# A change to a kernel

A Trainium2 kernel in raw Bass. Each change is traced through the code before it is run; then its result is given, and at the end why.

## The kernel

This version passes the check below. Parts that the changes do not touch are left out, as marked.

~~~python
from collections import namedtuple
from contextlib import ExitStack
import concourse.bass as bass
from concourse import mybir
ALU = mybir.AluOpType
ACT = mybir.ActivationFunctionType
AX_X = mybir.AxisListType.X
F32 = mybir.dt.float32
F32R = mybir.dt.float32r
F16 = mybir.dt.float16
I32 = mybir.dt.int32
U16 = mybir.dt.uint16
N = 625
NT = 5
NP = N // NT
NPC = NP + 1
NC = NT * NPC
BANK = 512
PART = (NC // 4 * 2 + 2, NC - NC // 4 * 2 - 2)
LEFT = BANK - PART[0]
# ... lines 21 to 27 left out
UNIT = 3
UNIT_COLS = UNIT * SLOT
# ... lines 30 to 34 left out
def semaphores(nc, tag, ctx):
# ... lines 36 to 40 left out
    def sem(name):
        made.append(nc.alloc_semaphore(f"{tag}_{name}"))
        return made[-1]
# ... lines 44 to 49 left out
def row_statistics(v, stats, x, k):
    half = x.shape[2] // 2
    for i in range(2):
        last = v.bn_stats(stats[:, k, i, :], x[:, k, i * half:(i + 1) * half])
# ... lines 54 to 60 left out
    v.reciprocal(rstd[:, at], var[:, at]).then_inc(inverted, 1)
    dve.wait_ge(rooted, count)
    newton_rsqrt(v, then, rstd[:, at], var[:, at], tmp[:, at])
def fetch_rows(engine, source, h, k, loaded):
# ... lines 65 to 76 stand in the diff
    constants_ready = sem("load_constants_ready")
    @block.sync
    def _(sp):
        sp.wait_ge(units_left, 3)
        sp.wait_ge(all_added, 1)
        for k in (1, 3, 4):
            fetch_rows(sp, source, h, k, loaded)
    @block.gpsimd
    def _(pool):
        pool.wait_ge(units_left, 3)
# ... lines 87 to 92 left out
    @block.scalar
    def _(act):
        def copy_counts(k):
            ins = nc.scalar.copy(a[:, k, :], adj_all[:, k, :])
            if k < NT - 1:
                ins.then_inc(a_parts, 1)
            else:
                ins.then_inc(a_ready, 1)
        nc.scalar.preload_act_table(ACT.Sqrt)
        act.wait_ge(units_left, 3)
        for k in range(NT - 1):
            copy_counts(k)
        act.wait_ge(all_added, 1)
        for k in (0, 2):
# ... lines 107 to 119 stand in the diff
    return split, constants_ready
RING = 4
COPIES = 2
def layer_buffers(nc, tag, ctx, wide, dim, relations):
    fc = wide // 128
    made = {}
    def sb(name, shape, dt):
        made[name] = ctx.enter_context(nc.sbuf_tensor(f"{tag}_{name}", shape, dt))
# ... lines 128 to 135 left out
    sb("w_raw", [128, RING, wide], F32)
    sb("w_hi", [128, fc, wide], F32R)
    sb("w_lo", [128, fc, wide], F32R)
    sb("bias_rows", [NP, 2, dim], F32)
# ... lines 140 to 146 left out
    made["ps_g"] = ctx.enter_context(nc.psum_tensor(f"{tag}_ps_g", [128, 2, 2 * BANK], F32))
    made["ps_o"] = ctx.enter_context(nc.psum_tensor(f"{tag}_ps_o", [128, 2, 2, BANK], F32))
    return made
GROUPS = ((0, 1), (2,), (3,), (4,))
Weights = namedtuple("Weights", "source fc width first before used done order")
HOT = 35
Gcn = namedtuple("Gcn", "w bias bias_rows scale_next bias_loaded g_summed g_hi_ready g_ready o_summed o_taken inverted "
                        "rooted rows_ready hi_ready rows_split")
# ... lines 155 to 161 stand in the diff
    h_hi, h_lo = parts
    g_hi, g_lo, ps_g, ps_o, w_raw, w_hi, w_lo, a_raw, ones, part, inv_cols, inv_rows = (
        buffers[name] for name in ("g_hi", "g_lo", "ps_g", "ps_o", "w_raw", "w_hi", "w_lo", "a_raw", "ones", "part",
                                   "inv_cols", "inv_rows"))
    stats, moments, var, rstd, tmp, shift = (buffers[name] for name in ("stats", "moments", "var", "rstd", "tmp", "shift"))
    bias_rows, bias_cols = buffers["bias_rows"], buffers["bias_cols"]
    kinds = d["L2_gnn_w_rel1"].shape[0]
    rows_loaded, constants_ready = loaded
    w_loaded = [sem(f"w_loaded{s}") for s in range(RING)]
    w_hi_ready = sem("w_hi_ready")
    w_ready = sem("w_ready")
# ... lines 173 to 187 left out
    def weights(source, done, value, last_first=False):
        fc, width = source.shape[0] // 128, source.shape[1]
        before = steps[-1] if steps else None
        steps.append(Weights(source, fc, width, before.first + before.fc if before else 0, before,
                             before.used + before.fc - 1 if before else 0, (done, value),
# ... lines 193 to 202 left out
    def rgcn(number, slot=None):
# ... lines 204 to 211 left out
        kind_steps, root = [], None
        for r in range(kinds):
            kind_steps.append(weights(by_kind[r], p_summed, (r + 1) * NT, number == 1))
            if r == 0 and not to_rows:
                root = weights(by_root, e_summed, by_root.shape[1] // 128, number == 1)
        if to_rows:
            root = weights(by_root, o_summed, NT)
        ends = named(tag, "bias_loaded inverted rooted rows_ready hi_ready rows_split") if to_rows else [None] * 6
        return Rgcn(kind_steps, root, d[f"L2_gnn_b{number}"], by_root.shape[1], number, turned, g_hi_ready, g_ready, p_summed,
                    y_hi_ready, y_ready, e_summed, *others, o_summed, o_taken, ends[0],
                    bias_rows[:, slot] if to_rows else None, *ends[1:])
    l0b = gcn("l0b", "L0_gnn_W_gcn", "L0_gnn_b_gcn", 0, dinv)
    l1a = gcn("l1a", "L1_gnn_W1", "L1_gnn_b1", 1, dinv, "inverted rooted")
# ... lines 225 to 234 left out
    emb_parts = [g_lo[:, dim // 128, i * HOT:(i + 1) * HOT] for i in range(2)]
    typed = w_lo[0:HOT, dim // 128, :]
    def typed_number(w):
        return (l21.w[0], l21.root, *l21.w[1:]).index(w)
    def typed_bank(w):
        return ps_g[0:HOT, (0, 1, 0, 1)[typed_number(w)], :].rearrange("p (a c) -> p a c", a=2)[:, :, 0:w.width // 2]
    def out_rows(i, width):
        return ps_o[0:NP, i % 2, :, 0:width // 2]
    def parts_of(k):
        return (slice(0, 256), slice(256, dim)) if k == NT - 1 else (slice(0, dim),)
# ... lines 245 to 248 left out
    def gcn_bank(f):
        return ps_o[:, 1].rearrange("p a c -> p (a c)") if f == 2 else ps_g[:, 1 if f in (1, 4) else 0, :]
# ... lines 251 to 263 left out
    @block.sync
    def _(sp):
        def load_w(w):
            for i, f in enumerate(w.order):
                n = w.first + i
                if n >= RING:
                    sp.wait_ge(w_ready, n - RING + 1)
                sp.dma_start(w_raw[:, n % RING, 0:w.width], w.source[f * 128:(f + 1) * 128, :])\
                    .then_inc(w_loaded[n % RING], 16)
        def load_bias(layer):
            sp.dma_start(layer.bias_rows, layer.bias.unsqueeze(0).broadcast_to([NP, dim])).then_inc(layer.bias_loaded, 16)
        def load_counts(layer, r):
            n = copies(layer, r)
            if n > 2:
                sp.wait_ge(a_ready, n - 1)
# ... lines 279 to 323 left out
    def _(act):
        def w_high(w, f):
# ... lines 326 to 331 left out
            elif before is not None and f == before.order[-1]:
                act.wait_ge(*before.done)
            nc.scalar.copy(w_hi[:, f, 0:w.width], w_raw[:, n % RING, 0:w.width]).then_inc(w_hi_ready, 1)
        def typed_rows_high(w):
            act.wait_ge(typed_summed, typed_number(w) + 1)
            nc.scalar.copy(in_halves(typed[:, 0:w.width]), typed_bank(w)).then_inc(typed_high, 1)
        def summed_high(layer):
            for f in range(layer.w.fc):
                w_high(layer.w, f)
                act.wait_ge(layer.g_summed, f + 1)
                nc.scalar.copy(g_hi[:, f, :], gcn_chunk(f)).then_inc(layer.g_hi_ready, 1)
# ... lines 343 to 354 left out
        def turned_high(layer, k):
            act.wait_ge(layer.turned, k + 1)
            fc = layer.w[0].fc
            nc.scalar.copy(tile_columns(g_hi, k, fc), turned_tile(k, fc)).then_inc(layer.g_hi_ready, 1)
        def product_high(layer, r, k):
            act.wait_ge(layer.p_summed, r * NT + k + 1)
            bank = k + 1 if layer is l21 and r == 0 else k
            nc.scalar.copy(in_halves(h_hi[:, k, 0:layer.width]), out_rows(bank, layer.width)).then_inc(layer.y_hi_ready, 1)
        def take_counts(layer, r, done, value):
            act.wait_ge(a_loaded, 16 * (copies(layer, r) - 1))
            act.wait_ge(done, value)
            nc.scalar.copy(a[:], a_raw[:]).then_inc(a_ready, 1)
# ... lines 367 to 413 left out
        for k in range(NT):
            act.wait_ge(l1a.rows_ready, k + 1)
            for cols in parts_of(k):
                nc.scalar.copy(h_hi[:, k, cols], h[:, k, cols]).then_inc(l1a.hi_ready, 1)
# ... lines 418 to 437 left out
        nc.scalar.copy(a[:], adj_all[:]).then_inc(a_ready, 1)
# ... lines 439 to 441 left out
    def _(dve):
# ... lines 443 to 448 left out
        def w_low(w, f):
# ... lines 450 to 452 left out
            v.tensor_tensor(w_lo[:, f, 0:w.width], w_raw[:, n % RING, 0:w.width], w_hi[:, f, 0:w.width].bitcast(F32),
                            ALU.subtract).then_inc(w_ready, 1)
# ... lines 455 to 470 left out
        def normalise(layer, i, scale_next, relu):
# ... lines 472 to 482 left out
            if relu:
                for k in group:
                    v.tensor_scalar(h[:, k, 0:dim], h[:, k, 0:dim], 0.0, None, ALU.max).then_inc(layer.rows_ready, 1)
# ... lines 486 to 630 left out
        for layer, to in ((l21, l22), (l22, l23)):
# ... lines 632 to 645 left out
        for k in range(NT):
            dve.wait_ge(l23.o_summed, k + 1)
            rows = in_halves(h[:, k, 0:dim])
            v.tensor_tensor(rows, out_rows(k, dim), rows, ALU.add).then_inc(l23.o_taken, 1)
# ... lines 650 to 659 left out
    def _(pe):
        t = nc.tensor
        def edge_sums(f, tiles, to, wait_rows):
            for k in tiles:
                wait_rows(f, k)
                for i, rows in enumerate((h_hi, h_lo)):
                    for p in range(2):
                        at, cols = (LEFT, slice(0, PART[0])) if p == 0 else (BANK, slice(PART[0], NC))
# ... lines 668 to 679 left out
        def typed_rows(w):
            half = w.width // 2
            n = typed_number(w)
            pe.wait_ge(w_ready, w.first + 1)
# ... lines 684 to 690 left out
        def products(w, k, i, summed, g_ready=None):
            half = w.width // 2
# ... lines 693 to 695 left out
            for f in order:
                if k == 0:
# ... lines 698 to 701 left out
                    else:
                        pe.wait_ge(w_ready, w.first + w.order.index(f) + 1)
# ... lines 704 to 707 left out
                for n, (g, part_of_w) in enumerate(terms):
                    for a_half in range(2):
                        mm = t.matmul(ps_o[0:NP, i % 2, a_half, 0:half], g, part_of_w[:, a_half * half:(a_half + 1) * half],
# ... lines 711 to 714 left out
        def gcn_sums(layer, copy, before):
            pe.wait_ge(a_ready, copy)
# ... lines 717 to 732 left out
        def turn(k):
# ... lines 734 to 736 left out
            for f in range(l21.w[0].fc):
                mm = t.transpose(ps_g[:, k % 2, f * 128:f * 128 + NP], h[:, k, f * 128:(f + 1) * 128], ident[0:NP, 0:NP])
# ... lines 739 to 756 left out
        def counts(r):
            pe.wait_ge(a_ready, copies(l21, r))
# ... lines 759 to 762 left out
            for k in range(NT):
                for p in range(2):
                    at, cols = (LEFT, slice(0, PART[0])) if p == 0 else (BANK, slice(PART[0], NC))
                    mm = t.matmul(ps_g[:, 1, at:at + PART[p]], ones[:], a[:, k, cols], start=(k == 0), stop=(k == NT - 1))
            mm.then_inc(l21.counted, 1)
        def root_columns(layer):
            w = layer.root
# ... lines 770 to 773 left out
            for n in range(w.width // 128):
# ... lines 775 to 779 left out
                for f in order:
                    if n == 0 and by_type and f == w.fc - 1:
                        pe.wait_ge(typed_ready, typed_number(w) + 1)
                    elif n == 0:
                        pe.wait_ge(w_ready, w.first + w.order.index(f) + 1)
# ... lines 785 to 789 left out
                    for i, (part_of_w, g) in enumerate(terms):
                        for p in range(2):
                            at, cols = (LEFT, slice(0, PART[0])) if p == 0 else (BANK, slice(PART[0], NC))
                            mm = t.matmul(ps_g[:, n % 2, at:at + PART[p]], part_of_w, g[:, cols],
# ... lines 794 to 797 left out
        def kind_columns(layer, r):
            pe.wait_ge(a_ready, copies(layer, r))
# ... lines 800 to 809 left out
        def kind_rows(r):
            half = dim // 2
            def node_sums(i, tiles):
                for k in tiles:
                    if i == 0:
                        pe.wait_ge(l23.y_ready, r * NT + k + 1)
                    for rows in (h_hi, h_lo):
                        for a_half in range(2):
                            mm = t.matmul(ps_g[0:NP, i % 2, a_half * BANK:a_half * BANK + half],
                                          a[:, k, column(i):column(i) + NP], rows[:, k, a_half * half:(a_half + 1) * half],
                                          start=(k == 0 and rows is h_hi), stop=(k == NT - 1 and rows is h_lo))
                return mm
            pe.wait_ge(a_ready, copies(l23, r))
# ... lines 823 to 825 left out
                node_sums(i, range(NT - 1))
            for i in range(2):
                node_sums(i, (NT - 1,)).then_inc(l23.e_summed, 1)
# ... lines 829 to 838 stand in the diff
            elif f == 0:
                pe.wait_ge(a_ready, 1)
        for k in range(NT):
            pe.wait_ge(rows_loaded, k + 1)
# ... lines 843 to 870 left out
        for k in range(NT):
            if k >= 2:
                pe.wait_ge(l23.o_taken, k - 1)
            products(l23.root, k, k, l23.o_summed)
# ... lines 875 to 880 left out
WARM = 16
WARM_ROWS = 32
def by_runs(rows, run):
# ... lines 884 to 890 stand in the diff
    tiles = UNIT * units
    chunk = 17
    group = tiles // 6
# ... lines 894 to 903 left out
    with ExitStack() as ctx:
        def sb(name, shape, dt):
            return ctx.enter_context(nc.sbuf_tensor(f"{tag}_{name}", shape, dt))
        sem = semaphores(nc, tag, ctx)
# ... lines 908 to 939 left out
        ends = sb("ends", [types, 1], F32)
# ... lines 941 to 949 left out
        slot_flat = w_raw[:].rearrange("p f o -> p (f o)").bitcast(F16)[:, 0:2 * 2 * SLOT * chunk]
# ... lines 951 to 960 left out
        count_rows = sb("count_rows", [units, N], F16)
# ... lines 962 to 985 left out
        rstd = sb("rstd", [NP, NT], F32)
        tmp = sb("tmp", [NP, NT], F32)
        shift = sb("shift", [NP, NT], F32)
# ... lines 989 to 995 stand in the diff
        ps_rank = bank[0:EP, 0:rank_banks, 0:per * EC]
        ps_tile = bank[0:EC, sums_bank, 0:2 * types].rearrange("p (k a) -> p k a", a=2)
        ps_total = bank[0:types, small_bank, 0:2]
# ... lines 999 to 1018 left out
        root_loaded = sem("root_loaded")
# ... lines 1020 to 1069 left out
        root_g_ready = sem("root_g_ready")
# ... lines 1071 to 1080 left out
        block = ctx.enter_context(nc.Block())
        @block.sync
        def _(sp):
# ... lines 1084 to 1088 left out
            sp.dma_start(root_w[:], w_root.rearrange("(f p) o -> p f o", p=128)).then_inc(root_loaded, 16)
# ... lines 1090 to 1095 left out
            sp.dma_start(sums, bias.unsqueeze(0).broadcast_to([N, width])).then_inc(bias_stored, 16)
            sp.wait_ge(nodes_used, tiles // group)
            for f in range(fc):
                sp.dma_start(w_raw[:, f, :], w_first[f * 128:(f + 1) * 128, :]).then_inc(first_loaded, 16)
            sp.wait_ge(spare_stored, 16)
            sp.wait_ge(first_loaded, 16 * fc)
        @block.gpsimd
        def _(pool):
# ... lines 1104 to 1123 left out
            g.memset(ident[:], 0.0).then_inc(consts_ready, 1)
# ... lines 1125 to 1128 left out
            count_up(spare[:], [[SLOT, UNIT]], base=N + 1, channel=1)
            count_up(node_rows[:], [[NP, NT]], channel=1)
            pool.wait_ge(consts_ready, 17)
            keep(ident[:], ALU.not_equal, [[1, SLOT]], 1.0)
            pool.wait_ge(sources_ready, 1)
            pool.wait_ge(rows_stored, 32)
            for j in range(UNIT):
# ... lines 1136 to 1141 stand in the diff
                g.indirect_dma_start(out=sums, in_=h[:, d, 0:width], in_offset=None, compute_op=ALU.add,
                                     out_offset=bass.IndirectOffsetOnAxis(ap=node_rows[:, d:d + 1], axis=0))\
                    .then_inc(root_added, 16)
        @block.scalar
        def _(act):
# ... lines 1147 to 1150 left out
            s.copy(key_iota, iota[0:EP, 0:types].unsqueeze(2).broadcast_to([EP, types, EC])).then_inc(key_iota_ready, 1)
            act.wait_ge(consts_ready, 10)
            s.copy(earlier_keys, earlier[:].unsqueeze(1).broadcast_to([EC, types, EC])).then_inc(earlier_ready, 1)
# ... lines 1154 to 1164 left out
            s.copy(ident16[:], ident[:]).then_inc(iotas_ready, 1)
# ... lines 1166 to 1168 left out
                    .then_inc(normal, 1)
            act.wait_ge(loads_taken, 1)
            s.copy(loads_by[:], loads[:].unsqueeze(3).broadcast_to([EP, 2, EC, SLOT_RUN])).then_inc(loads_by_ready, 1)
# ... lines 1172 to 1178 stand in the diff
            def take(n):
                act.wait_ge(o_summed, n + 1)
                s.copy(h[:, n // 2, n % 2 * half:(n % 2 + 1) * half], bank[0:NP, 4 + n % 2, 0:half]).then_inc(o_taken, 1)
            take(0)
            mid = SLOT // 2
            s.copy(rank_iotas[:, 0:mid, :],
                   rank_iota[0:NP, 0:mid].unsqueeze(2).broadcast_to([NP, mid, part_units])).then_inc(rank_iota_ready, 1)
            take(1)
            s.copy(rank_iotas[:, mid:SLOT, :],
                   rank_iota[0:NP, mid:SLOT].unsqueeze(2).broadcast_to([NP, mid, part_units])).then_inc(rank_iota_ready, 1)
            take(2)
            for k in range(NT):
                s.copy(third_iota[:, k], iota[0:NP, 0:UNIT].unsqueeze(2).broadcast_to([NP, UNIT, units]))
            s.copy(node_number[:], node_col[:].unsqueeze(2).broadcast_to([NP, NT, units])).then_inc(rank_iota_ready, 1)
# ... lines 1193 to 1195 left out
            s.copy(count_rows[:, 0:4 * NP], bank[0:units, 0, 0:4 * NP])
            s.copy(count_rows[:, 4 * NP:N], bank[0:units, 1, 0:NP]).then_inc(count_rows_ready, 1)
            act.wait_ge(deg_inverted, 1)
            s.activation(dinv[:], dinv[:], ACT.Sqrt).then_inc(deg_rooted, 1)
# ... lines 1200 to 1206 stand in the diff
            v = nc.vector
            chain = [0]
            def then(ins):
# ... lines 1210 to 1237 left out
            then(v.tensor_copy(ends[:], ps_end[:, 0:1]))
            then(v.tensor_tensor(base[:], ends[:], lots[:, 0:1], ALU.subtract))
            dve.wait_ge(diagonal_ready, 1)
            v.tensor_scalar(bases, diagonal_keys, base[:, 0:1], float(lot_slots), ALU.mult, ALU.mult).then_inc(bases_ready, 1)
            then(v.tensor_copy(plan[0:1, 3, 0:1], ps_lots[0:1, 0:1]))
            then(v.tensor_scalar(plan[0:1, 3, 1:2], ps_lots[0:1, 0:1], -3.0, None, ALU.add))
            then(v.tensor_scalar(plan[0:1, 3, 2:3], ps_lots[0:1, 0:1], -1.0, None, ALU.add))
            v.tensor_scalar(behind[:], iota[0:types, 0:units], ends[:, 0:1], None, ALU.is_ge).then_inc(behind_ready, 1)
# ... lines 1246 to 1254 left out
            for b0, b1 in ((0, 3), (3, rank_banks - 1), (rank_banks - 1, rank_banks)):
# ... lines 1256 to 1259 left out
                cols = (k1 - k0) * EC // (b1 - b0)
                def banked(a):
                    return a.rearrange("p (b c) -> p b c", b=b1 - b0)
                then(v.tensor_tensor(banked(place[:, k0 * EC:k1 * EC]), ps_rank[:, b0:b1, 0:cols],
# ... lines 1264 to 1300 left out
            v.tensor_copy(plan[0:1, 0, 0:units], type_row[0:1, :])
# ... lines 1302 to 1305 left out
            v.tensor_scalar(src_index[:], ps_slot[:, 0, 0:tiles], -1.0, 0.0, ALU.add, ALU.max).then_inc(sources_ready, 1)
# ... lines 1307 to 1310 left out
            v.tensor_scalar(slot_dst[:, 0:tiles], ps_dst, 0.5, None, ALU.max)
# ... lines 1312 to 1346 left out
            then(v.tensor_copy(plan[0:1, 1, 0:units], third[:]))
            then(v.tensor_tensor_scan(flags[:], third[:], zeros[:].broadcast_to([1, units]), 0.0, ALU.add, ALU.add))
            then(v.tensor_copy(plan[0:1, 2, 0:units], flags[:]))
# ... lines 1350 to 1352 left out
            v.reciprocal(dinv[:], deg[:]).then_inc(deg_inverted, 1)
# ... lines 1354 to 1361 left out
            newton_rsqrt(v, then, dinv[:], deg[:], deg_tmp[:])
# ... lines 1363 to 1390 left out
            v.tensor_copy(list_now[:], ps_first)
            then(v.scalar_tensor_tensor(row_none, row_list, 0.0, spare[:].unsqueeze(1).broadcast_to([SLOT, units, UNIT]),
                                        ALU.is_equal, ALU.mult))
            then(v.scalar_tensor_tensor(row_index[:].rearrange("p (u t) -> p u t", t=UNIT), row_none, -1.0, row_list,
# ... lines 1395 to 1397 left out
            for j in range(UNIT):
                v.tensor_scalar(pick[:, j, :], list_now[:], slot_dst[:, j:j + 1], None, ALU.is_equal)
            for j in range(UNIT):
                dve.wait_ge(first_split, j + 1)
                v.tensor_tensor(e_lo[:, j, :], e_raw[:, j, :], e_hi[:, j, :].bitcast(F32), ALU.subtract)
        @block.tensor
        def _(pe):
# ... lines 1405 to 1409 left out
            def turn(f):
                if f == 0:
                    pe.wait_ge(normal, NT)
                if f >= 2:
                    pe.wait_ge(root_g_ready, f - 1)
                for d in range(NT):
                    mm = t.transpose(ps_turned(f, d), h[:, d, f * 128:(f + 1) * 128], ident[0:NP, 0:NP])
                mm.then_inc(turned, 1)
            done = [0]
            def root(count):
                for i in range(done[0], done[0] + count):
                    n, f = i // fc, i % fc
                    cols = slice(n % 2 * half, (n % 2 + 1) * half)
                    out = bank[0:NP, 4 + n % 2, 0:half]
                    if i == 0:
                        pe.wait_ge(root_loaded, 16)
# ... lines 1426 to 1433 stand in the diff
            def slots(n):
                pe.wait_ge(chunk_ready, n + 1)
                for c in range(chunk):
# ... lines 1437 to 1496 left out
            root(6)
            for n in range(EC // chunk):
                slots(n)
                root(4 if n < EC // chunk - 1 else 6)
            for n in range(tiles // group):
                counts(n)
                root(1 if n == 2 else 0)
# ... lines 1504 to 1517 left out
            pe.wait_ge(root_g_ready, fc)
# ... lines 1519 to 1522 left out
            root(5)
# ... lines 1524 to 1528 left out
            root(5)
# ... lines 1530 to 1532 left out
            pe.wait_ge(list_ready, 1)
            flat = row_list.rearrange("p u t -> p (u t)")
            t.transpose(ps_list[:, 0, :], flat[:, 0:SLOT], ident[:])
            t.transpose(ps_list[0:tiles - SLOT, 1, :], flat[:, SLOT:tiles], ident[:]).then_inc(list_turned, 1)
# ... lines 1537 to 1543 stand in the diff
COLUMNS = 17
# ... lines 1545 to 1551 stand in the diff
    keys = second.kinds * NT * 2
    tiles2 = LOTS * keys
    room = LOTS * SLOT
    passes_max = (E + room - 1) // room
# ... lines 1556 to 1559 left out
    with ExitStack() as ctx:
        def sb(name, shape, dt):
            return ctx.enter_context(nc.sbuf_tensor(f"{tag}_{name}", shape, dt))
        all_added, units_left, counts_stored = ends
# ... lines 1564 to 1570 left out
        bank = ctx.enter_context(nc.psum_tensor(f"{tag}_ps", [SLOT, 8, BANK], F32))
# ... lines 1572 to 1604 left out
        again_rows = column_rows(again_slot[:], e_raw[:].rearrange("p j f -> p (j f)").bitcast(F16))
# ... lines 1606 to 1613 left out
        before = sb("before", [EP, keys], F32)
        most = sb("most", [1, 1], F32)
        pos_i = sb("pos_i", [EP, EC], I32)
        hi_i = sb("hi_i", [EP, EC], I32)
        lo_i = sb("lo_i", [EP, EC], I32)
        type_i = sb("type_i", [NP, NT], I32)
# ... lines 1620 to 1625 stand in the diff
        index_ready = sem("index_ready")
        gathered = [sem(f"gathered{j}") for j in range(UNIT)]
        scattered = [sem(f"scattered{j}") for j in range(UNIT)]
# ... lines 1629 to 1632 left out
        w_ready = sem("w_ready")
# ... lines 1634 to 1657 left out
        def count(eng):
            return eng.value_load(plan[0:1, 3, 0:1], min_val=1, max_val=units - 1)
        def last_unit(eng):
            return eng.value_load(plan[0:1, 3, 2:3], min_val=lead_units + key_units + 1, max_val=units - 2)
# ... lines 1662 to 1675 left out
        def kinds_again(eng):
            return eng.value_load(passes[0:1, 3:4], min_val=1, max_val=second.kinds)
# ... lines 1678 to 1681 left out
        def has_third(eng, u):
            return eng.value_load(plan[0:1, 1, bass.ds(u, 1)], min_val=0, max_val=1)
# ... lines 1684 to 1697 left out
        @block.sync
        def _(sp):
            def load(u, first):
                kind = sp.value_load(plan[0:1, 0, bass.ds(u, 1)], min_val=0, max_val=w_rel.shape[0] - 1)
                if first:
                    sp.sem_inc(list_loaded, 16)
                else:
                    sp.wait_ge(picked, u)
                    sp.dma_start(list_now[:], targets[bass.ds(u, 1), :].broadcast_to([SLOT, UNIT_COLS]))\
                        .then_inc(list_loaded, 16)
                for f in range(fc):
# ... lines 1709 to 1711 left out
                    sp.wait_ge(w_ready, fc * u - fc + f + 1)
                    sp.dma_start(w_raw[:, f, :], w_rel[bass.ds(kind, 1), f * 128:(f + 1) * 128, :].rearrange("a f o -> f (a o)"))\
# ... lines 1714 to 1718 left out
            for i, a in enumerate((second.src, second.dst, second.etype)):
                sp.dma_start(raw[:, i, :], a.rearrange("(p c) -> p c", p=EP)).then_inc(edges_loaded, 16)
            with nc.allow_non_contiguous_dma(reason="five node types per partition"):
                sp.dma_start(type_i[:], second.node_types.rearrange("(k p) -> p k", p=NP)).then_inc(types_loaded, 16)
            end = count(sp)
# ... lines 1724 to 1729 stand in the diff
                again_keys = keys_again(sp)
                with sp.Fori(0, kinds_again(sp)) as kind:
                    with sp.Fori(0, tiles_again(sp)) as m:
# ... lines 1733 to 1739 left out
        @block.gpsimd
        def _(pool):
# ... lines 1742 to 1744 left out
            def gather(u, n):
                nc.gpsimd.tensor_copy(src_now[:], src_index[:, bass.ds(UNIT * u, UNIT)]).then_inc(index_ready, 1)
                wait(index_ready, n)
                for j in range(UNIT):
                    nc.gpsimd.indirect_dma_start(out=e_raw[:, j, :], out_offset=None, in_=rows,
                                                 in_offset=bass.IndirectOffsetOnAxis(ap=src_now[:, j:j + 1], axis=0))\
                        .then_inc(gathered[j], 16)
            def scatter(u, n, third):
                nc.gpsimd.tensor_copy(row_now[:], row_index[:, bass.ds(UNIT * u, UNIT)]).then_inc(index_ready, 1)
# ... lines 1754 to 1768 left out
            def thirds_to(u):
                return pool.value_load(plan[0:1, 2, bass.ds(u, 1)], min_val=0, max_val=units)
# ... lines 1771 to 1777 left out
            for d in (NT - 2, NT - 1):
                nc.gpsimd.indirect_dma_start(out=sums, in_=second.h[:, d, 0:width], in_offset=None, compute_op=ALU.add,
                                             out_offset=bass.IndirectOffsetOnAxis(ap=node_rows[:, d:d + 1], axis=0))\
                    .then_inc(root_added, 16)
# ... lines 1782 to 1792 left out
            pool.wait_ge(root_added, 16 * NT)
            scatter(0, 4, has_third(pool, 0))
            rest = pool.value_load(plan[0:1, 3, 1:2], min_val=0, max_val=units - 4)
# ... lines 1796 to 1802 left out
            rest = pool.value_load(plan[0:1, 3, 1:2], min_val=0, max_val=units - 4)
# ... lines 1804 to 1810 left out
        @block.scalar
        def _(act):
            nc.scalar.preload_act_table(ACT.Copy)
            def split_e(u, j):
                act.wait_ge(gathered[j], 16 * u)
                nc.scalar.copy(e_hi[:, j, :], e_raw[:, j, :]).then_inc(e_hi_ready, 1)
            def split_w(u, f):
                act.wait_ge(w_loaded[f], 16 * u + 16)
                nc.scalar.copy(w_hi[:, f, :], w_raw[:, f, :]).then_inc(w_hi_ready, 1)
            def copy_key(k):
                act.wait_ge(key_counted, k + 3)
                nc.scalar.copy(cnt[:, bass.ds(k, 1), :].rearrange("p a c -> p (a c)"), ps_b[0:NP, 0:HALF])\
                    .then_inc(key_copied, 1)
            def one_unit(u, key_pair=None, more=True):
                third = has_third(act, u)
                def split_g(tiles):
                    per = per_bank(tiles)
                    for f in range(0, fc, per):
                        act.wait_ge(g_summed, fc * u + f + per)
                        nc.scalar.copy(g_hi[:, f:f + per, 0:tiles * SLOT], sums_in_bank(f // per, tiles)).then_inc(g_hi_ready, per)
# ... lines 1831 to 1857 left out
            nc.scalar.copy(node_iotas[:], node_iota[:, 0:NP].unsqueeze(2).broadcast_to([SLOT, NP, LOTS])).then_inc(iotas_ready, 1)
# ... lines 1859 to 1863 left out
            nc.scalar.dma_start(second.adj.rearrange("k a p c -> p (k a) c"), cnt).then_inc(adj_stored, 16)
# ... lines 1865 to 1867 left out
            act.wait_ge(y_ready, 2 * last_unit(act) + 4)
            act.sem_inc(units_left, 1)
        @block.vector
        def _(dve):
# ... lines 1872 to 1877 left out
            ends = running[:, :, EC - 1]
# ... lines 1879 to 1895 left out
            def running_counts():
# ... lines 1897 to 1899 left out
                v.tensor_tensor(part_cnt[:, 1:keys], ends[:, 1:keys], ends[:, 0:keys - 1], ALU.subtract).then_inc(counted, 1)
# ... lines 1901 to 1995 left out
            def split_w(u, f):
                dve.wait_ge(w_hi_ready, fc * u + f + 1)
                v.tensor_tensor(w_lo[:, f, :], w_raw[:, f, :], w_hi[:, f, :].bitcast(F32), ALU.subtract)\
                    .then_inc(w_ready, 1)
# ... lines 2000 to 2036 left out
            adj_all = second.adj_all
# ... lines 2038 to 2046 left out
            with dve.Fori(lead_units + key_units, last_unit(dve)) as n:
                one_unit(unit(n))
            one_unit(unit(last_unit(dve)), more=False)
            half_rows = adj_all[:].rearrange("p k (a c) -> p (k a) c", c=HALF)
            with dve.Fori(1, count_passes(dve)) as n:
                p = pass_number(n)
                done = [0]
                def then_again(ins):
                    done[0] += 1
                    ins.then_inc(pass_step, 1)
                    dve.wait_ge(pass_step, PASS_STEPS * p - PASS_STEPS + done[0])
                then_again(v.tensor_scalar(rank[:], rank[:], float(room), None, ALU.subtract))
                tiles_of_edges(then_again)
                assert done[0] == PASS_STEPS
# ... lines 2061 to 2078 left out
            dve.sem_inc(units_left, 1)
        @block.tensor
        def _(pe):
# ... lines 2082 to 2099 left out
            def one_unit(u, key_pair=None):
                third = has_third(pe, u)
                def sums_and_products(tiles):
                    cols = tiles * SLOT
# ... lines 2104 to 2106 left out
                    for f in range(fc):
# ... lines 2108 to 2113 left out
                        for j in range(UNIT):
                            for part, e in enumerate((e_hi, e_lo)):
                                mm = t.matmul(sums, e[:, j, f * 128:(f + 1) * 128], pick[:, j, 0:cols],
# ... lines 2117 to 2120 left out
                    for f in range(fc):
# ... lines 2122 to 2124 left out
                        pe.wait_ge(w_ready, fc * u + f + 1)
# ... lines 2126 to 2154 left out
            with pe.Fori(1, count_passes(pe)) as n:
# ... lines 2156 to 2160 left out
                close_lists()
                with pe.Fori(0, kinds_again(pe)) as kind:
                    with pe.Fori(0, tiles_again(pe)) as n:
# ... lines 2164 to 2169 stand in the diff
    types0 = d["L0_gnn_W_rel"].shape[0]
    types2 = d["L2_gnn_w_rel1"].shape[0]
    units = slots_of(types0, UNIT) // UNIT
    adj2 = nc.dram_tensor("adj2", (types2 * NT, 2, NP, HALF), U16, kind="Internal").ap()
    targets = nc.dram_tensor("targets", (units, UNIT_COLS), F32, kind="Internal").ap()
    rows0 = nc.dram_tensor("rows0", (N, dim), F32, kind="Internal").ap()
    sums0 = nc.dram_tensor("sums0", (N + UNIT_COLS, dim), F32, kind="Internal").ap()
    with ExitStack() as ctx:
        x = ctx.enter_context(nc.sbuf_tensor("x_rows", [NP, NT, dim], F32))
        rows = ctx.enter_context(nc.sbuf_tensor("h_rows", [128, NT * wide], F32))
        h = rows[0:NP].rearrange("p (k f) -> p k f", f=wide)
        ident = ctx.enter_context(nc.sbuf_tensor("ident", [128, 128], F32))
        adj_all = ctx.enter_context(nc.sbuf_tensor("adj_all", [NP, NT, NC], U16))
        dinv = ctx.enter_context(nc.sbuf_tensor("dinv", [NP, NT], F32))
        sem = semaphores(nc, "layers", ctx)
# ... lines 2185 to 2190 stand in the diff
                return part.enter_context(nc.sbuf_tensor(name, shape, dt))
            slot_dst = sb("s0_slot_dst", [SLOT, UNIT * units], F32)
            src_index = sb("s0_src_index", [SLOT, UNIT * units], I32)
            row_index = sb("s0_row_index", [SLOT, UNIT * units], I32)
            row_inv = sb("s0_row_inv", [SLOT, UNIT * units], F32)
            plan = sb("s0_plan", [1, 4, units], I32)
            node_rows = sb("node_rows", [NP, NT], I32)
            list_rows = sb("list_rows", [SLOT, 2, SLOT], F32)
            list_now = sb("list_now", [SLOT, UNIT_COLS], F32)
            e_raw = sb("e_raw", [SLOT, UNIT, dim], F32)
            w_raw = sb("w_raw", [128, dim // 128, dim], F32)
# ... lines 2202 to 2215 stand in the diff
        inv_dram = nc.dram_tensor("inv_rows", (types2, NC), F32, kind="Internal").ap()
# ... lines 2217 to 2223 stand in the diff
        "L2_gnn_node_emb", "L2_gnn_w_rel1", "L2_gnn_w_root1", "L2_gnn_b1", "L2_gnn_w_rel2", "L2_gnn_w_root2",
        "L2_gnn_b2", "L2_gnn_w_rel3", "L2_gnn_w_root3", "L2_gnn_b3", "L3_gnn_W", "L3_gnn_b"]
def kernel(**inputs):
# ... lines 2227 to 2240 left out
~~~

## The check

Each version is built for the chip and then run in the instruction-level simulator with its race detector on. The run must end, and the outputs must be finite and agree with the reference within bounds. A version can fail by a data race, a semaphore race, a deadlock, NaN or inf, wrong values, a read of memory that it has not written, or a refusal by the build. The simulator fills memory that was never written with NaN and refuses most reads of bytes that still belong to an earlier tile. The race detector takes semaphore waits and drains, with what follows from them, as order. Queue order serves between TensorE's matmuls and transposes, except in the row-tile case below; on another engine it does not order a compute instruction's write after an earlier compute instruction's read, whatever the distance. It also counts as data races, when nothing orders them, two engines on one PSUM bank and 32-partition quadrant, reads included; two matmuls from different row tiles of one tiling mode into one bank and quadrant; and two Pool instructions in which different Q7 cores both read or both write the same 16 partitions, the cores being counted from each operand's start partition. A wait on an engine's compute instruction covers its earlier compute instructions. Most reads of SBUF or PSUM bytes last written under another tensor's name are refused, padding included.

## Change 1, to the kernel above

~~~diff
--- before.py
+++ after.py
@@ -65,12 +65,13 @@
     rows = source.rearrange("(k p) f -> p k f", p=NP)
     for part in (slice(0, 112), slice(112, NP)):
         engine.dma_start(h[part, k, 0:rows.shape[2]], rows[part, k, :]).then_inc(loaded[k], 16)
-def load_rows(nc, block, sem, ends, source, loaded, h, parts, dinv, adj_all, a, a_parts, a_ready, buffers):
+def load_rows(nc, block, sem, ends, root_summed, source, loaded, h, parts, dinv, adj_all, a, a_parts, a_ready, buffers):
     width = source.shape[1]
     fc = width // 128
     h_hi, h_lo = parts
     all_added, units_left, counts_stored = ends
     ones_f, ones, g_hi, g_lo = (buffers[name] for name in ("ones_f", "ones", "g_hi", "g_lo"))
+    joined = sem("load_joined")
     hi_ready = sem("load_hi_ready")
     split = sem("load_split")
     ones_set = sem("load_ones_set")
@@ -107,13 +108,23 @@
             fetch_rows(nc.scalar, source, h, k, loaded)
         copy_counts(NT - 1)
         act.wait_ge(counts_stored, 1)
+        act.wait_ge(root_summed, 1)
         for k in range(NT):
-            act.wait_ge(loaded[k], 32)
+            if k < NT - 1:
+                act.wait_ge(loaded[k], 32)
+            else:
+                act.wait_ge(joined, 1)
             nc.scalar.activation(h_hi[:, k, 0:width], h[:, k, 0:width], ACT.Copy, scale=dinv[:, k:k + 1]).then_inc(hi_ready, 1)
     @block.vector
     def _(dve):
         v = nc.vector
         for k in range(NT):
+            if k == 0:
+                dve.wait_ge(root_summed, 1)
+            if k == NT - 1:
+                dve.wait_ge(loaded[k], 32)
+                v.tensor_tensor(h[:, k, width // 2:width], h[:, k, width // 2:width],
+                                buffers["ps_o"][0:NP, 0, 0, 0:width // 2], ALU.add).then_inc(joined, 1)
             dve.wait_ge(hi_ready, k + 1)
             v.scalar_tensor_tensor(h_lo[:, k, 0:width], h[:, k, 0:width], dinv[:, k:k + 1], h_hi[:, k, 0:width].bitcast(F32),
                                    ALU.mult, ALU.subtract).then_inc(split, 1)
@@ -155,7 +166,6 @@
 Rgcn = namedtuple("Rgcn", "w root bias width number turned g_hi_ready g_ready p_summed y_hi_ready y_ready e_summed e_taken "
                           "counted counts_taken inv_ready acc_ready o_summed o_taken bias_loaded bias_rows inverted rooted "
                           "rows_ready hi_ready rows_split")
-AWAKE = 5
 def layers(nc, block, sem, ends, buffers, loaded, x, h, acc, parts, a, a_parts, a_ready, adj_all, adj, inv_dram, dinv, ident, d, out):
     _, units_left, _ = ends
     dim = x.shape[2]
@@ -829,10 +839,6 @@
             for i in range(2, NT):
                 pe.wait_ge(l23.e_taken, r * NT + i - 1)
                 node_sums(i, range(NT)).then_inc(l23.e_summed, 1)
-        pe.wait_ge(units_left, 3)
-        for i in range(AWAKE):
-            t.matmul(ps_o[:, 0, 0, :].rearrange("p (a c) -> p a c", c=128), ident[:],
-                     ident[:].unsqueeze(1).broadcast_to([128, 4, 128]), start=True, stop=True)
         def wait_counts(f, k):
             if f == 0 and k < NT - 1:
                 pe.wait_ge(a_parts, k + 1)
@@ -884,7 +890,7 @@
     return rows.rearrange("p (a r) -> p a r", r=run)
 def prepare(nc, tag, types, units, src, dst, etype, x_dram, w_root, bias, w_first, x, h, ident, slot_dst, src_index,
             row_index, row_inv, plan, dinv, rows, sums, spare_rows, node_rows, list_rows, list_now,
-            e_raw, w_raw, pick, e_hi, e_lo, root_added):
+            e_raw, w_raw, pick, e_hi, e_lo, root_added, root_last):
     width = x.shape[2]
     fc = width // 128
     half = width // 2
@@ -989,7 +995,7 @@
         totals = sb("totals", [NP, NT], F32)
         squares = sb("squares", [NP, NT], F32)
         minus_mean = sb("minus_mean", [NP, NT], F32)
-        root_g = sb("root_g", [128, fc, N], F32)
+        root_g = sb("root_g", [128, fc, (NT - 1) * NP], F32)
         root_w = sb("root_w", [128, fc, width], F32)
         bank = ctx.enter_context(nc.psum_tensor(f"{tag}_ps", [SLOT, 8, BANK], F32))
         sums_bank, small_bank = 6, 7
@@ -1136,6 +1142,8 @@
                 g.indirect_dma_start(out=e_raw[:, j, :], out_offset=None, in_=rows,
                                      in_offset=bass.IndirectOffsetOnAxis(ap=src_index[:, j:j + 1], axis=0))\
                     .then_inc(first_gathered, 16)
+            pool.wait_ge(root_g_ready, fc)
+            g.memset(h[:, NT - 1, half:width], 0.0)
             pool.wait_ge(bias_stored, 16)
             for d in range(NT - 2):
                 pool.wait_ge(o_taken, 2 * d + 2)
@@ -1172,7 +1180,7 @@
             for f in range(fc):
                 act.wait_ge(turned, f + 1)
                 s.copy(root_g[:, f, 0:4 * NP], bank[:, 2 * (f % 2), 0:4 * NP])
-                s.copy(root_g[:, f, 4 * NP:N], bank[:, 2 * (f % 2) + 1, 0:NP]).then_inc(root_g_ready, 1)
+                s.copy(root_last[:, f, :], bank[:, 2 * (f % 2) + 1, 0:NP]).then_inc(root_g_ready, 1)
             act.wait_ge(chunk_ready, 1)
             s.copy(node_iota, iota[:, 1:SLOT + 1].unsqueeze(2).broadcast_to([SLOT, SLOT, group])).then_inc(node_iota_ready, 1)
             act.wait_ge(rows_stored, 32)
@@ -1200,7 +1208,7 @@
             act.wait_ge(first_gathered, 16 * UNIT)
             for j in range(UNIT):
                 s.copy(e_hi[:, j, :], e_raw[:, j, :]).then_inc(first_split, 1)
-            for n in range(5, 2 * NT):
+            for n in range(5, 2 * NT - 1):
                 take(n)
         @block.vector
         def _(dve):
@@ -1426,8 +1434,8 @@
                         pe.wait_ge(root_g_ready, fc)
                     if f == 0 and n >= 2:
                         pe.wait_ge(o_taken, n - 1)
-                    mm = t.matmul(out, root_g[:, f, n // 2 * NP:(n // 2 + 1) * NP], root_w[:, f, cols],
-                                  start=(f == 0), stop=(f == fc - 1))
+                    g = root_g[:, f, n // 2 * NP:(n // 2 + 1) * NP] if n // 2 < NT - 1 else root_last[:, f, :]
+                    mm = t.matmul(out, g, root_w[:, f, cols], start=(f == 0), stop=(f == fc - 1))
                     if f == fc - 1:
                         mm.then_inc(o_summed, 1)
                 done[0] += count
@@ -1537,7 +1545,7 @@
             pe.wait_ge(first_ready, 1)
             t.matmul(ps_first, ones[:], first_list[:].rearrange("p t s -> p (t s)"), start=True, stop=True)\
                 .then_inc(first_spread, 1)
-            root(10 * fc - done[0])
+            root((2 * NT - 1) * fc - done[0])
 HALF = NC // 2
 LOTS = 4
 PASS_STEPS = 9
@@ -1545,7 +1553,7 @@
 LEAD = 6
 Background = namedtuple("Background", "src dst etype kinds adj adj_all ident h node_types emb")
 def add_means(nc, tag, units, w_rel, rows, sums, plan, src_index, slot_dst, row_index, row_inv, targets, node_rows, list_rows,
-              list_now, e_raw, w_raw, pick, e_hi, e_lo, root_added, second, block, sem, ends):
+              list_now, e_raw, w_raw, pick, e_hi, e_lo, root_added, second, block, sem, ends, w_root, root_last, root_summed):
     width = rows.shape[1]
     fc = width // 128
     half = width // 2
@@ -1620,6 +1628,7 @@
         type_f = sb("type_f", [NP, NT], F32)
         emb_count = second.emb.shape[0]
         is_type = sb("is_type", [NP, emb_count, NT], F32)
+        root_loaded = sem("root_loaded")
         list_stored = sem("list_stored")
         list_loaded = sem("list_loaded")
         w_loaded = [sem(f"w_loaded{f}") for f in range(fc)]
@@ -1724,6 +1733,9 @@
             sp.wait_ge(list_stored, 32)
             with sp.Fori(1, end) as u:
                 load(nc.s_assert_within(u, 1, units - 2, skip_runtime_bounds_check_because="as above"), False)
+            for f in range(fc):
+                sp.wait_ge(w_ready, fc * end - fc + f + 1)
+                sp.dma_start(w_raw[:, f, half:width], w_root[f * 128:(f + 1) * 128, half:width]).then_inc(root_loaded, 16)
             halves = second.adj.rearrange("k a p c -> (k a) p c")
             with sp.Fori(1, count_passes(sp)) as n:
                 p = pass_number(n)
@@ -2164,6 +2176,12 @@
                         count_key(key_number(2 * NT * kind + n), 0, keys * p)
             t.matmul(bank[0:EP, 6, 0:HALF], ones[:], node_iota[0:EP, :], start=True, stop=True, skip_group_check=True)\
                 .then_inc(units_left, 1)
+            pe.wait_ge(units_left, 3)
+            pe.wait_ge(root_loaded, 16 * fc)
+            for f in range(fc):
+                mm = t.matmul(bank[0:NP, 4, 0:half], root_last[:, f, :], w_raw[:, f, half:width],
+                              start=(f == 0), stop=(f == fc - 1))
+            mm.then_inc(root_summed, 1)
 def gnn_kernel(nc, d, out):
     dim = d["x"].shape[1]
     wide = dim + d["L2_gnn_node_emb"].shape[1]
@@ -2185,6 +2203,7 @@
         rows_loaded = [sem(f"rows_loaded{i}") for i in range(NT)]
         means_sem = semaphores(nc, "means", ctx)
         root_added = means_sem("root_added")
+        root_summed = means_sem("root_summed")
         ends = [means_sem(name) for name in ("all_added", "units_left", "counts_stored")]
         with ExitStack() as part:
             def sb(name, shape, dt):
@@ -2202,14 +2221,16 @@
             pick = sb("pick", [SLOT, UNIT, UNIT_COLS], F32R)
             e_hi = sb("e_hi", [SLOT, UNIT, dim], F32R)
             e_lo = sb("e_lo", [SLOT, UNIT, dim], F32R)
+            root_last = sb("root_last", [128, dim // 128, NP], F32)
             prepare(nc, "prep", types0, units, d["src"], d["dst"], d["edge_type_34"], d["x"], d["L0_gnn_W_root"],
                     d["L0_gnn_b_rgcn"], d["L0_gnn_W_rel"][0], x, h, ident, slot_dst, src_index, row_index, row_inv, plan,
                     dinv, rows0, sums0[0:N, :], sums0[N:N + UNIT_COLS, :], node_rows, list_rows, list_now, e_raw, w_raw, pick,
-                    e_hi, e_lo, root_added)
+                    e_hi, e_lo, root_added, root_last)
             block = ctx.enter_context(nc.Block())
             add_means(nc, "l0_means", units, d["L0_gnn_W_rel"], rows0, sums0, plan, src_index, slot_dst, row_index,
                       row_inv, targets, node_rows, list_rows, list_now, e_raw, w_raw, pick, e_hi, e_lo, root_added, Background(d["src"], d["dst"], d["edge_type_3"], types2, adj2, adj_all, ident, h,
-                                                   d["node_type_3"], d["L2_gnn_node_emb"]), block, means_sem, ends)
+                                                   d["node_type_3"], d["L2_gnn_node_emb"]), block, means_sem, ends, d["L0_gnn_W_root"],
+                      root_last, root_summed)
         parts = [ctx.enter_context(nc.sbuf_tensor(f"h_{part}", [NP, NT, wide], F32R)) for part in ("hi", "lo")]
         a = ctx.enter_context(nc.sbuf_tensor("a", [NP, NT, NC], F32R))
         acc = rows[:, 0:wide // 128 * NC].rearrange("p (f c) -> p f c", c=NC)
@@ -2217,7 +2238,7 @@
         buffers = layer_buffers(nc, "layers", ctx, wide, dim, types2)
         a_ready = sem("a_ready")
         a_parts = sem("a_parts")
-        loaded = load_rows(nc, block, sem, ends, sums0[0:N, :], rows_loaded, h, parts, dinv, adj_all, a, a_parts, a_ready, buffers)
+        loaded = load_rows(nc, block, sem, ends, root_summed, sums0[0:N, :], rows_loaded, h, parts, dinv, adj_all, a, a_parts, a_ready, buffers)
         layers(nc, block, sem, ends, buffers, loaded, x, h, acc, parts, a, a_parts, a_ready, adj_all, adj2, inv_dram, dinv, ident, d, out)
 _INS = ["x", "src", "dst", "edge_type_3", "edge_type_34", "node_type_3", "L0_gnn_W_rel", "L0_gnn_W_root",
         "L0_gnn_b_rgcn", "L0_gnn_W_gcn", "L0_gnn_b_gcn", "L1_gnn_W1", "L1_gnn_b1", "L1_gnn_W2", "L1_gnn_b2",
~~~

### Trace

1. Hunks in order.
   - `load_rows`: new argument `root_summed`, new semaphore `joined`. ACT waits on `root_summed`. For k = 4, DVE adds `buffers["ps_o"][0:NP, 0, 0, 0:width // 2]` into the right half of `h[:, 4]`.
   - `AWAKE` and its `units_left` wait and matmuls into `ps_o[:, 0, 0, :]` go.
   - `prepare`: `root_g` shrinks to 4 * 125 columns, and `root_last` holds the last node tile. Pool clears `h[:, 4, half:width]`. `take` ends at n = 8, and `root` ends at 9 * fc.
   - `add_means`: SP loads the right half of `w_root` into `w_raw` under `root_loaded`. PE computes the missing product into `bank[0:NP, 4, 0:half]` and increments `root_summed`.
   - `gnn_kernel`: allocates `root_last` in `part` and passes the names through.

2. Does `prepare` still produce and consume the same count?
   - Before, n ran 0..9 with fc matmuls each. Now the last call runs `root((2 * NT - 1) * fc - done[0])`, so n ends at 8.
   - n = 8 is the left half of tile 4. Its `g` comes from `root_last`, since 8 // 2 = 4.
   - `take(8)` waits for `o_summed` 9, which the ninth group gives. The printed PE waits `o_taken, n - 1` reach 7, and the printed Pool waits reach 6.
   - Any wait for `o_taken` 10 in omitted lines is not visible.

3. Who writes `root_last`? ACT copies `bank[:, 2 * (f % 2) + 1, 0:NP]`, shape [128, 125], and increments `root_g_ready`. ACT can read PSUM, and both shapes are [128, NP]. PE waits for `root_g_ready` fc before its first product. The tensor lives in `part`, so it keeps one name through `add_means`.

4. Could the Pool memset of `h[:, 4, half:width]` meet a reader?
   - PE transposes read `h`. ACT raises `root_g_ready` only after `turned` f + 1, so a count of fc covers them all.
   - The store of rows was awaited as `rows_stored` 32 earlier on Pool.
   - `take(8)` writes only columns 0..half - 1. The scatter-add of tile 4 comes in `add_means`, after the Block change and later Pool waits. It adds zeros in the right half, which leaves the bias and the means in `sums`.

5. Does SP overwrite `w_raw` too early?
   - Unit loads use `w_ready` fc * u - fc + f + 1. With u = `end` this is the new wait, so unit end - 1 has finished with chunk f.
   - `w_ready` comes from the DVE subtraction, which reads `w_raw` after ACT's `w_hi` copy, so both readers are done.
   - The loop issues fc DMAs with 16 each, and PE waits for the full 16 * fc. No intermediate count is relied on.

6. Is the new PE group free to use bank 4? PE adds its own `units_left` increment and then waits for 3. ACT and DVE give the other two at their ends. The group has `start` at f = 0 and `stop` at f = fc - 1. The operands are fp32, K = 128, M = 125 and N = half, within one bank. There is no cycle: SP reaches its loads before anything depends on `root_summed`. The removed `units_left` wait in `layers` is replaced by the same wait earlier on PE.

7. Do later writes wait for the PE reads of `root_last` and `w_raw`?
   - Both lie in `part`, whose bytes return to `parts`, `a` and the layer buffers.
   - `h_hi` is written after ACT's `root_summed` wait, and `h_lo` after DVE's.
   - `copy_counts(k)` for k = 0..3 writes `a` after only `units_left` 3, and `copy_counts(NT - 1)` also runs before the new wait. At that moment PE may still be reading `root_last`.
   - Does `a` overlap `root_last`? With dim 512 and wide 640, the two `parts` take 25600 bytes and `a` the next 12600, up to 38200 relative to the start of `part`. The tensors before `root_last` come to roughly 36 KB, so an overlap is plausible. `units` and some allocations are not printed, so this race stays possible and unproved.

8. Where does DVE read the product?
   - PE writes `bank[0:NP, 4, 0:half]`, in the tensor `l0_means_ps`, shape [SLOT, 8, BANK], all eight banks. Its `ExitStack` closes at the end of `add_means`.
   - `layer_buffers` then allocates `layers_ps_g`, [128, 2, 1024] fp32, 8192 bytes or four banks, and `layers_ps_o`, four more.
   - If the placement starts at bank 0, `ps_o[:, 0, 0, :]` is bank 4. The addresses agree and the value is the intended one.
   - The order also holds: DVE waits for `root_summed`, which rides on the last matmul. PSUM keeps its data, and the Trainium skill says VectorE may read it in fp32. The add has one PSUM input, which is within that engine's limit.

9. Is the read allowed by the check? It refuses most reads of bytes last written under another tensor's name.
   - The last writer of bank 4 before this read is the `add_means` matmul, under the name `l0_means_ps`. The read goes through `layers_ps_o`.
   - Could anything write `ps_o[0:NP, 0, 0]` under the new name first? The only early writer was the `AWAKE` loop, and it is deleted; had it stayed, it would have overwritten the product.
   - Later `ps_o` writers, such as `products`, belong to layers that need the rows this read makes.
   - So the bytes belong to the earlier tensor on every schedule. The change shares `w_raw` and `root_last` by passing the same handles, but `add_means` passes no PSUM handle on.

10. Remaining places. `joined` has one increment of 1 and one wait for 1, and ACT reads `h[:, 4]` only after it. For k = 4 DVE then waits `hi_ready` 5, which ACT gives after `joined`, so there is no cycle. `root_g` loses 500 bytes per chunk and `root_last` takes them.

11. Weighing. The possible overlap of `a` with `root_last` depends on unprinted sizes. The `ps_o` read in step 9 is met on every schedule, since the handle differs from the writer's and nothing writes it first. The forecast is a refused read of memory still holding another tensor's data, at the k = 4 addition in `load_rows`.

Verdict before the run: it reads memory that it has not written, or goes out of bounds (chance of passing: 10 in 100).

### Result

The version read memory that it had not written, or went out of bounds.

~~~text
RuntimeError: Attempt to read data for psum tensor layers_ps_o (id: 4) accessed memory that's potentially conflicting with
  - l0_means_ps (line 1579, 
~~~

## Trying a fix

Step 9 found this fault: the addition in `load_rows` reads bank 4 as `layers_ps_o` (id: 4), while `add_means` wrote it as `l0_means_ps`; the message is cut after line 1579. The addition belongs where `bank` is live. Step 7's possible early writes over `root_last` need `root_summed` too.

~~~diff
--- before.py
+++ after.py
@@ -66,5 +66,5 @@
     for part in (slice(0, 112), slice(112, NP)):
         engine.dma_start(h[part, k, 0:rows.shape[2]], rows[part, k, :]).then_inc(loaded[k], 16)
-def load_rows(nc, block, sem, ends, root_summed, source, loaded, h, parts, dinv, adj_all, a, a_parts, a_ready, buffers):
+def load_rows(nc, block, sem, ends, root_summed, joined, source, loaded, h, parts, dinv, adj_all, a, a_parts, a_ready, buffers):
     width = source.shape[1]
     fc = width // 128
@@ -72,5 +72,4 @@
     all_added, units_left, counts_stored = ends
     ones_f, ones, g_hi, g_lo = (buffers[name] for name in ("ones_f", "ones", "g_hi", "g_lo"))
-    joined = sem("load_joined")
     hi_ready = sem("load_hi_ready")
     split = sem("load_split")
@@ -83,7 +82,9 @@
         for k in (1, 3, 4):
             fetch_rows(sp, source, h, k, loaded)
+        sp.wait_ge(root_summed, 1)
     @block.gpsimd
     def _(pool):
         pool.wait_ge(units_left, 3)
+        pool.wait_ge(root_summed, 1)
         nc.gpsimd.memset(ones_f[:, 0:128], 1.0)
         nc.gpsimd.memset(ones_f[:, 128:128 + NT], 0.0).then_inc(ones_set, 1)
@@ -102,4 +103,5 @@
         nc.scalar.preload_act_table(ACT.Sqrt)
         act.wait_ge(units_left, 3)
+        act.wait_ge(root_summed, 1)
         for k in range(NT - 1):
             copy_counts(k)
@@ -109,5 +111,4 @@
         copy_counts(NT - 1)
         act.wait_ge(counts_stored, 1)
-        act.wait_ge(root_summed, 1)
         for k in range(NT):
             if k < NT - 1:
@@ -120,10 +121,4 @@
         v = nc.vector
         for k in range(NT):
-            if k == 0:
-                dve.wait_ge(root_summed, 1)
-            if k == NT - 1:
-                dve.wait_ge(loaded[k], 32)
-                v.tensor_tensor(h[:, k, width // 2:width], h[:, k, width // 2:width],
-                                buffers["ps_o"][0:NP, 0, 0, 0:width // 2], ALU.add).then_inc(joined, 1)
             dve.wait_ge(hi_ready, k + 1)
             v.scalar_tensor_tensor(h_lo[:, k, 0:width], h[:, k, 0:width], dinv[:, k:k + 1], h_hi[:, k, 0:width].bitcast(F32),
@@ -1554,5 +1549,6 @@
 Background = namedtuple("Background", "src dst etype kinds adj adj_all ident h node_types emb")
 def add_means(nc, tag, units, w_rel, rows, sums, plan, src_index, slot_dst, row_index, row_inv, targets, node_rows, list_rows,
-              list_now, e_raw, w_raw, pick, e_hi, e_lo, root_added, second, block, sem, ends, w_root, root_last, root_summed):
+              list_now, e_raw, w_raw, pick, e_hi, e_lo, root_added, second, block, sem, ends, w_root, root_last, root_summed,
+              last_loaded, joined):
     width = rows.shape[1]
     fc = width // 128
@@ -2090,4 +2086,8 @@
                 dve.sem_inc(waited, 1)
             dve.sem_inc(units_left, 1)
+            dve.wait_ge(root_summed, 1)
+            dve.wait_ge(last_loaded, 32)
+            last_rows = second.h[:, NT - 1, half:width]
+            v.tensor_tensor(last_rows, last_rows, bank[0:NP, 4, 0:half], ALU.add).then_inc(joined, 1)
         @block.tensor
         def _(pe):
@@ -2205,4 +2205,5 @@
         root_added = means_sem("root_added")
         root_summed = means_sem("root_summed")
+        joined = means_sem("root_joined")
         ends = [means_sem(name) for name in ("all_added", "units_left", "counts_stored")]
         with ExitStack() as part:
@@ -2231,5 +2232,5 @@
                       row_inv, targets, node_rows, list_rows, list_now, e_raw, w_raw, pick, e_hi, e_lo, root_added, Background(d["src"], d["dst"], d["edge_type_3"], types2, adj2, adj_all, ident, h,
                                                    d["node_type_3"], d["L2_gnn_node_emb"]), block, means_sem, ends, d["L0_gnn_W_root"],
-                      root_last, root_summed)
+                      root_last, root_summed, rows_loaded[NT - 1], joined)
         parts = [ctx.enter_context(nc.sbuf_tensor(f"h_{part}", [NP, NT, wide], F32R)) for part in ("hi", "lo")]
         a = ctx.enter_context(nc.sbuf_tensor("a", [NP, NT, NC], F32R))
@@ -2239,5 +2240,5 @@
         a_ready = sem("a_ready")
         a_parts = sem("a_parts")
-        loaded = load_rows(nc, block, sem, ends, root_summed, sums0[0:N, :], rows_loaded, h, parts, dinv, adj_all, a, a_parts, a_ready, buffers)
+        loaded = load_rows(nc, block, sem, ends, root_summed, joined, sums0[0:N, :], rows_loaded, h, parts, dinv, adj_all, a, a_parts, a_ready, buffers)
         layers(nc, block, sem, ends, buffers, loaded, x, h, acc, parts, a, a_parts, a_ready, adj_all, adj2, inv_dram, dinv, ident, d, out)
 _INS = ["x", "src", "dst", "edge_type_3", "edge_type_34", "node_type_3", "L0_gnn_W_rel", "L0_gnn_W_root",
~~~

Writer and reader of bank 4 now share the handle `bank`, and no space is added. VectorE increments `units_left` before its new waits; the tile 4 fetch on SP needs nothing from the later VectorE rows, so no cycle appears. The `root_summed` waits on ACT, Pool and SP keep later tensors off `root_last`. Left-out early writes or a left-out wait for `o_taken` 10 could still fail it, though a pass is likelier. Chance of passing: 77 in 100.

The patched version ran through, but was refused by a rule of the check.

~~~text
negative_wait: it waits on a semaphore against a negative constant, or a register that may be negative, for which a chip waits for ever: leave such a wait out: ['SP_tmp_1565', 'SP_tmp_1569', 'SP_tmp_1573', 'SP_tmp_1577', 'SP_tmp_1581']
~~~

### A second try, on top of the first

The refused read of the first try is gone and the patched version ran through; a second fault of change 1, hidden until then, now shows. The five names `SP_tmp_1565` to `SP_tmp_1581` are SP registers. The new loop in `add_means` waits on SP for `fc * end - fc + f + 1`, once per chunk, and the five names likely mean fc = 6, as -fc + f + 1 is negative for every f but the last. Here `end` is loaded from `plan`; if the rule does not use its `min_val=1` and allows zero, the threshold is -5 for f = 0 and fc = 6. The similar waits in `load` stand under `Fori(1, end)` with an asserted lower bound. A repair has to drop the subtraction. For f = fc - 1 the threshold is exactly `fc * end`, which covers every chunk, so one wait before the loop suffices.

~~~diff
--- before.py
+++ after.py
@@ -1730,6 +1730,6 @@
             with sp.Fori(1, end) as u:
                 load(nc.s_assert_within(u, 1, units - 2, skip_runtime_bounds_check_because="as above"), False)
+            sp.wait_ge(w_ready, fc * end)
             for f in range(fc):
-                sp.wait_ge(w_ready, fc * end - fc + f + 1)
                 sp.dma_start(w_raw[:, f, half:width], w_root[f * 128:(f + 1) * 128, half:width]).then_inc(root_loaded, 16)
             halves = second.adj.rearrange("k a p c -> (k a) p c")
~~~

`fc * end` has no negative term and is the count that the last of the old waits already reached, so it ends on the same schedule and every chunk of `w_raw` has been read. The run already went through, so the order elsewhere is likely sound. The remaining risk is that the rule treats any register loaded from `plan` as possibly negative; the existing wait for `2 * last_unit(act) + 4` speaks against that, though its offset leaves some doubt. Chance of passing: 84 in 100.

The patched version passed the check.

The run confirms the second patch under this check, not on a chip. Neither refusal comes back, with more order than needed: row 0's `h_lo` waits for tile 4, and chunk loads lose their overlap with later splits, so "ends on the same schedule" is false for early chunks. "need `root_summed` too" and "has to drop the subtraction" were guesses: no run tested the extra waits alone, or an asserted bound on `end`. The reading that the rule allows zero for `end` accounts for all five names if fc = 6: with `end` at 0 the last threshold is 0, not negative. That last threshold always equals `fc * end`, which the check accepts in the second patch.

## Why change 1 failed

The deciding rule for the first refusal comes from the check's statement: most reads of bytes last written under another tensor's name are refused. The passing kernel had the same two allocations but no such read; the first printed user of that slice was the `AWAKE` matmul, a write.

The run showed a second rule: a wait must not be against a register that may be negative, for which a chip waits for ever. The passing kernel has no printed wait computed from `end`. `value_load` gives `end` a `min_val` of 1, and from 1 upward the old threshold is at least 1. So a chip hangs there only if `plan` holds less. For an `end` of 1 or more the second patch mends nothing that a chip would meet: it quiets the check and makes the early chunk loads wait longer.

A chip knows no tensor names. If `ps_g` takes banks 0 to 3 and `ps_o` starts at bank 4, the old read finds the product, ordered by the semaphore on the last matmul, so likely only the checker objects to it. The placement is not printed, and that version was not run on a chip.

The trace in hindsight. Step 9 decided the first refusal. Step 5 recounted the threshold for `end` and its order, which hold for `end` of 1 or more, but did not ask whether a register computed with a subtraction may be negative; the second refusal lay there. Step 7 rested on a guess: the values of `dim` and `units` are not printed, and five refused waits, with the last wait's threshold plain `fc * end`, suggest fc = 6 and so `dim` = 768, not 512, which changes its sizes. The patched version holds later writes on ACT, Pool and SP behind `root_summed`, so its pass does not settle whether step 7's overlap was real. Step 8's bank 4 for `ps_o` is conditional, as stated there: `l0_means_ps` spans all eight banks, so the conflict does not confirm bank 4.

To carry over. When a change hands a PSUM result from one phase to the next, check that the reader uses the handle the writer used; a matching bank in a tensor allocated afterwards is refused by this check until it is written under its own name. When a wait's count is computed from a loaded register, check also that it has no subtraction that could take it below zero, as far as the check can tell; the `min_val=1` at the load was not enough here.
